# A change to a kernel

A Trainium2 kernel in raw Bass. Each change is traced through the code before it is run; then its result is given, and at the end why.

## The inputs

The reference program's inputs, by name, type and shape:

~~~text
L0_attn_x: float32 [4, 1024, 1024]
L0_attn_Wq: float32 [1024, 1024]
L0_attn_Wv: float32 [1024, 1024]
L0_attn_Wg: float32 [1024, 1024]
L0_attn_Wo: float32 [1024, 1024]
L0_attn_beta: float32 [16]
L0_attn_ln_g: float32 [1024]
L0_attn_ln_b: float32 [1024]
L0_ffn_router_w: float32 [64, 1024]
L0_ffn_w1: float32 [64, 384, 1024]
L0_ffn_v1: float32 [64, 384, 1024]
L0_ffn_w2: float32 [64, 384, 1024]
~~~

## The kernel

This version passes the check below. Parts that the changes do not touch are left out, as marked.

~~~python
from contextlib import ExitStack
import numpy as np
import concourse.bass as bass
from concourse import mybir
F32 = mybir.dt.float32
F32R = mybir.dt.float32r
I32 = mybir.dt.int32
ALU = mybir.AluOpType
ACT = mybir.ActivationFunctionType
AX_X = mybir.AxisListType.X
P = 128
TB = 512
NT = TB // P
# ... lines 14 to 21 left out
def build(nc, x, proj_w, ew, router, lam_in, g_in, b_in, out, batches, seq, experts):
    D = x.shape[1]
    KC = D // P
    FF = ew.shape[3] * 4 // (KC * 2)
    FC = FF // P
    NTOK = batches * seq
    NB = NTOK // TB
    assert seq == 2 * TB and KC == 8 and experts == (NB - 2) * EPB + EARLY + 1 and experts <= SEL
    PW = ew.shape[3]
    PK = KC // 4
    assert PW == PK * 2 * FF == FC * (D // 2)
    XW = D + SEL
    HT = 2 * TB * batches
    NPJ = 4 * KC
    RN = 1.0 / D
    ctx = ExitStack()
    with ctx:
        sem_of = {}
        def sem(name):
            sem_of[name] = ctx.enter_context(nc.semaphore(name))
            return sem_of[name]
        top = [0]
# ... lines 44 to 46 left out
        def place(name, shape, dt, at=None):
            size = int(np.prod(shape[1:])) * 4
            if at is None:
                at = top[0]
                top[0] += size
            assert at + size <= slab_bytes, (name, at, size)
            t = nc.alloc_sbuf_tensor_at(name, shape, dt, offset=slab_at + at, align_bytes=4)
            return t
        ident = place("ident", [P, P], F32)
# ... lines 56 to 67 left out
        col_hi = place("col_hi", [P, 2, NT], F32R)
        half = place("half", [P, 4], F32)
        xT_hi = place("xT_hi", [P, KC, TB], F32R)
        xT_lo = place("xT_lo", [P, KC, TB], F32R)
        at_y = top[0]
        yb = place("yb", [P, KC, TB], F32)
        z_lo = place("z_lo", [P, KC, TB], F32R, at_y)
        at_g = top[0]
        gb = place("gb", [P, KC, TB], F32)
        z_hi = place("z_hi", [P, KC, TB], F32R, at_g)
        pw_raw = place("pw_raw", [P, 2, KC, P], F32)
        pw_hi = place("pw_hi", [P, 2, KC, P], F32R)
        pw_lo = place("pw_lo", [P, 2, KC, P], F32R)
        st = place("st", [P, TB], F32)
        sq = place("sq", [P, TB], F32)
        y_sum = place("y_sum", [P, TB], F32)
        q_sum = place("q_sum", [P, TB], F32)
# ... lines 85 to 92 stand in the diff
        ew_lo = place("ew_lo", [P, 3, PW], F32R)
        xg = place("xg", [P, XW], F32)
        gT_hi = place("gT_hi", [P, KC, P], F32R)
        gT_lo = place("gT_lo", [P, KC, P], F32R)
        sh = place("sh", [P, FF], F32)
        hh = place("hh", [P, FF], F32)
        hT_hi = place("hT_hi", [P, FC, P], F32R)
        hT_lo = place("hT_lo", [P, FC, P], F32R)
        ys = place("ys", [P, D], F32)
        end_e = top[0]
        top[0] = at_e
        at_x = top[0]
        xt = place("xt", [P, 8, D], F32)
        pw2_hi = place("pw2_hi", [P, 2, KC, P], F32R, at_x)
        pw2_lo = place("pw2_lo", [P, 2, KC, P], F32R, at_x + 2 * KC * P * 4)
        rt_hi = place("rt_hi", [P, 2, KC, P], F32R)
        rt_lo = place("rt_lo", [P, 2, KC, P], F32R)
        keys = place("keys", [P, HT // 2], F32)
        key_base = place("key_base", [P, HT // 2], F32)
        key_iota = place("key_iota", [P, HT // 2], I32, top[0] - HT * 4)
# ... lines 113 to 125 left out
        rs = place("rs", [P, 2, NT], F32)
        sm = place("sm", [P, 2, NT], F32)
        nmr = place("nmr", [P, 2, NT], F32)
        top8 = place("top8", [P, 8], F32)
        ln2 = place("ln2", [P, 2, KC], F32)
        ln2_hi = place("ln2_hi", [P, 2, KC], F32R)
        ln6 = place("ln6", [P, KC, P], F32)
        l1 = place("l1", [P, SLOTS], F32)
        l2 = place("l2", [SEL, 2 * SLOTS], F32)
        lf = place("lf", [SEL, SLOTS], F32)
        ka = place("ka", [P, SEL], I32)
        kb = place("kb", [P, SEL], I32)
        kc = place("kc", [P, SEL], I32)
        assert top[0] <= slab_bytes, top[0]
        psX = ctx.enter_context(nc.psum_tensor("psX", [P, 2, TB], F32))
        psH = ctx.enter_context(nc.psum_tensor("psH", [P, 2, TB], F32))
        psY = ctx.enter_context(nc.psum_tensor("psY", [P, 2, TB], F32))
# ... lines 143 to 148 stand in the diff
        s_vconst = sem("s_vconst")
        s_lam = sem("s_lam")
        s_rhi, s_rlo = sem("s_rhi"), sem("s_rlo")
        s_xld = [sem(f"s_xld{u}") for u in range(8)]
        s_xst = [sem(f"s_xst{u}") for u in range(8)]
        s_wst = sem("s_wst")
        s_spare = sem("s_spare")
        s_x0, s_x1 = sem("s_x0"), sem("s_x1")
        s_rw = sem("s_rw")
        s_clear = sem("s_clear")
        s_bn = sem("s_bn")
        s_nm = sem("s_nm")
# ... lines 161 to 166 stand in the diff
        s_shf = sem("s_shf")
        s_ex = sem("s_ex")
        s_tk = sem("s_tk")
        s_wm = sem("s_wm")
        s_mT = sem("s_mT")
        s_key = sem("s_key")
        s_ext = sem("s_ext")
        s_l1 = sem("s_l1")
        s_l2 = sem("s_l2")
        s_mrg = sem("s_mrg")
        s_lf = sem("s_lf")
        s_lfT = sem("s_lfT")
        s_ix = sem("s_ix")
        s_pw = [sem(f"s_pw{u}") for u in range(2)]
        s_pwhi, s_pwlo = sem("s_pwhi"), sem("s_pwlo")
        s_pj = sem("s_pj")
        s_vq = sem("s_vq")
        s_go = sem("s_go")
        s_car = sem("s_car")
        s_st0 = sem("s_st0")
        s_sq = sem("s_sq")
        s_sum0 = sem("s_sum0")
        s_sum = sem("s_sum")
        s_smm = sem("s_smm")
        s_col = sem("s_col")
        s_rsy = sem("s_rsy")
        s_tT = sem("s_tT")
        s_t6 = sem("s_t6")
        s_ln = sem("s_ln")
        s_lnT = sem("s_lnT")
        s_l6 = sem("s_l6")
        s_sh = sem("s_sh")
        s_t = sem("s_t")
        s_z = sem("s_z")
        s_zhi, s_zlo = sem("s_zhi"), sem("s_zlo")
# ... lines 202 to 208 stand in the diff
        s_ewu = sem("s_ewu")
        s_gi = sem("s_gi")
        s_g = sem("s_g")
        s_w = sem("s_w")
        s_gT = sem("s_gT")
        s_ghi, s_glo = sem("s_ghi"), sem("s_glo")
        s_si = sem("s_si")
        s_hh = sem("s_hh")
        s_hT = sem("s_hT")
        s_hhi, s_hlo = sem("s_hhi"), sem("s_hlo")
        s_ys = sem("s_ys")
        s_sci = sem("s_sci")
        s_sc = sem("s_sc")
        s_passed = sem("s_passed")
        N_PAR = 3
        NTILE = NTOK // P
# ... lines 225 to 247 left out
        def each_out(eng, last, body):
            if last:
# ... lines 250 to 263 left out
        def bank_of(k):
            return psY if k == 2 else psA if k == 3 else psX if k % 2 == 0 or k >= NTILE - KC else psH
# ... lines 266 to 268 left out
        def wait_alone(eng, semaphore, value):
            eng.wait_ge(semaphore, value)
            eng.sem_inc(s_passed, 1)
        block = ctx.enter_context(nc.Block())
        @block.sync
        def _(sp):
            def load_x(k):
                sp.dma_start(xt[:, k % 8, :], x[bass.ds(k * P, P), :]).then_inc(s_xld[k % 8], 16)
            def load_proj(j, r, known=False):
                if not known:
                    sp.wait_ge(s_pwlo, NPJ * j + r - 1)
                sp.dma_start(pw_raw[:, r % 2, :, :].rearrange("p k c -> p (k c)"),
                             proj_w[r, :, :]).then_inc(s_pw[r % 2], 16)
            def copy_x(i):
                sp.dma_start(out[bass.ds(i * P, P), :], x[bass.ds(i * P, P), :]
                             ).then_inc(s_x0 if i < NT else s_x1, 16)
            def store_w(q):
                wait_alone(sp, s_wm, q + 1)
                for s in range(NT):
# ... lines 288 to 293 stand in the diff
                                 ).then_inc(s_xst[(k + 1) % 8], 16)
                if 8 <= k + 7 < NTILE:
                    sp.wait_ge(s_xst[(k - 1) % 8], 16 * ((k - 1) // 8 + 1))
                    wait_alone(sp, s_pT, k)
                    load_x(k + 7)
                if k % NT == 0 and k >= 2 * NT:
                    store_w(k // NT - 2)
            def load_piece(e, c, n_prev=None):
# ... lines 302 to 309 stand in the diff
            def load_first(e):
# ... lines 311 to 318 stand in the diff
            load_proj(0, 1, True)
            sp.dma_start(r_raw[:, :, :], router).then_inc(s_rw, 16)
            for k in range(NT, 2 * NT):
                load_x(k)
            sp.dma_start(lam[:, :], lam_in).then_inc(s_par, 16)
            sp.dma_start(ln_g[:, :], g_in).then_inc(s_par, 16)
            sp.dma_start(ln_b[:, :], b_in).then_inc(s_par, 16)
            for k in range(-1, 2):
                router_step(k)
            load_proj(0, 2)
            router_step(2)
            load_proj(0, 3)
            router_step(3)
            for p in range(2 * KC):
                for k in tiles_under(p)[0]:
                    router_step(k)
                load_proj(0, p + 4)
                for k in tiles_under(p)[1]:
                    router_step(k)
                if 8 <= p < 8 + NT:
                    copy_x(p - 8)
            for m in range(KC):
# ... lines 341 to 351 stand in the diff
                    store_w(NB - 1)
                next_xn(0, mm)
                for w in range(2):
                    load_proj(0, 3 * KC + 2 * mm + w + 4)
                for i in range(2):
                    copy_x(copied + 2 * mm + i)
            copied += KC
            for mm in range(KC // 2):
                for a in range(2, 6):
                    load_proj(1, 4 * mm + a + 2)
                    copy_x(copied + 5 * mm + a - 2)
                copy_x(copied + 5 * mm + 4)
            assert copied + 5 * KC // 2 == NTILE
            sp.wait_ge(s_l1, SLOTS // 8)
            sp.dma_start(l2[:, SLOTS:2 * SLOTS], l1[SEL:2 * SEL, :]).then_inc(s_l2, 16)
            for m in range(2, KC + 2):
                load_proj(1, 2 * KC + m + 2)
            for mm in range(KC // 2):
# ... lines 370 to 376 stand in the diff
                if mm > 0:
                    load_rest(mm)
                for w in range(2):
                    load_proj(1, 3 * KC + 2 * mm + w + 4)
                if mm == 0:
                    load_rest(0)
                    load_first(1)
                else:
                    load_first(mm + 1)
            def run(j, e0, last):
                def vq(mm):
                    for a in range(2, 6):
                        if a == 4:
                            load_rest(e0 + mm + 1)
                        sp.wait_ge(s_pwlo, n1(j, mm, a) + 1)
                        sp.dma_start(pw_raw[:, a % 2, :, :].rearrange("p k c -> p (k c)"),
                                     proj_w[4 * mm + a + 2, :, :]).then_inc(s_pw[a % 2], 16)
                    load_first(e0 + mm + 2)
                each_vq(sp, vq)
                for m in range(2, KC + 2):
                    sp.wait_ge(s_pwlo, ng(j, m) + 1)
                    sp.dma_start(pw_raw[:, m % 2, :, :].rearrange("p k c -> p (k c)"),
# ... lines 399 to 408 left out
                def outp(mm, loads, splits):
                    if not last:
                        next_xn(j, mm)
                    load_rest(e0 + 7 + mm)
                    for w in range(2, 4):
                        if loads:
                            sp.wait_ge(s_pwlo, n2(j, mm, w) + 1)
                            sp.dma_start(pw_raw[:, w % 2, :, :].rearrange("p k c -> p (k c)"),
# ... lines 417 to 419 left out
                each_out(sp, last, outp)
            phases(sp, run)
        @block.gpsimd
        def _(pool):
            pool.sem_inc(s_sum, 1)
            pool.memset(ident[:, :], 0.0).then_inc(s_const, 1)
            pool.wait_ge(s_const, 1)
            pool.affine_select(out=ident[:, :], in_=ident[:, :], compare_op=ALU.not_equal, fill=1.0, base=0,
# ... lines 428 to 454 left out
            def gather(e):
                pool.tensor_copy(g_idx[:, :], idx[:, bass.ds(e, 1)]).then_inc(s_gi, 1)
                wait_alone(pool, s_gi, e + 1)
                pool.indirect_dma_start(xg[:, :], None, scratch,
                                        bass.IndirectOffsetOnAxis(ap=g_idx[:, 0:1], axis=0)
# ... lines 460 to 464 left out
            def scatter(e, adds):
                wait_alone(pool, s_sc, 16 * (e + 1))
                wait_alone(pool, s_acc, 16 * (adds + 2))
                pool.tensor_copy(s_idx[:, :], idx[:, bass.ds(e, 1)]).then_inc(s_sci, 1)
                pool.wait_ge(s_sci, e + 1)
                wait_alone(pool, s_ys, e + 1)
                pool.indirect_dma_start(out, bass.IndirectOffsetOnAxis(ap=s_idx[:, 0:1], axis=0),
# ... lines 472 to 485 left out
            def z_lo_of(j, m):
                pool.wait_ge(s_zhi, KC * j + m + 1)
                pool.tensor_tensor(z_lo[:, m, :], yb[:, m, :], z_hi[:, m, :].bitcast(F32),
                                   ALU.subtract).then_inc(s_zlo, 1)
            def add_out(j, mm):
                wait_alone(pool, s_go, 16 * j + 8 + 2 * mm + 2 + 2)
                pool.dma_start(out[bass.ds(j * TB, TB), bass.ds(mm * 2 * P, 2 * P)]
                               .rearrange("(t p) c -> p t c", p=P), ot[:, bass.ds((mm % 2) * NT, NT), :],
# ... lines 494 to 508 left out
                z_lo_of(0, m)
            pool.wait_ge(s_x0, 16 * NT)
            for mm in range(KC // 2):
                wait_alone(pool, s_acc, 16 * (mm + 2))
                add_out(0, mm)
            wait_alone(pool, s_smm, 1)
            clear_sums(1)
            for mm in range(KC // 2):
                for h in range(2):
                    add_sums(1, mm, h)
            inv_std_y(1)
            for m in range(KC - 1):
                z_lo_of(1, m)
            pool.wait_ge(s_x1, 16 * (NTILE - NT))
            for mm in range(KC // 2):
                if mm == 0:
                    pool.wait_ge(s_ix, 5)
# ... lines 526 to 532 stand in the diff
                    scatter(mm - 1, KC // 2 + mm)
                    gather_next(mm)
                    wait_alone(pool, s_sc, 16 * (mm + 1))
                add_out(1, mm)
                if mm == 0:
                    gather_next(0)
            def run(j, e0, last):
                wait_alone(pool, s_smm, j)
                clear_sums(j)
                def vq(mm):
                    add_sums(j, mm, 0)
                    scatter(e0 + mm, 4 * j)
                    gather_next(e0 + mm + 1)
                    add_sums(j, mm, 1)
                each_vq(pool, vq)
                inv_std_y(j)
                scatter(e0 + 4, 4 * j)
# ... lines 550 to 556 left out
                    scatter(e0 + 6 + mm, 4 * j + mm)
                    if splits:
                        gather_next(e0 + 7 + mm)
                    wait_alone(pool, s_sc, 16 * (e0 + 6 + mm + 2))
                    add_out(j, mm)
                each_out(pool, last, outp)
            phases(pool, run)
            scatter(experts - 1, 4 * NB)
            pool.wait_ge(s_sc, 16 * (experts + 1))
        @block.scalar
        def _(act):
            act.sem_inc(s_go, 2)
            def normalize(k):
                act.wait_ge(s_nm, group_of(k) + 1)
                c = slice(k % NT, k % NT + 1)
                act.activation(xt[:, k % 8, :], xt[:, k % 8, :], ACT.Identity, bias=nmr[:, k // NT % 2, c],
                               scale=rs[:, k // NT % 2, c]).then_inc(s_xn, 1)
            def turned_hi(k):
# ... lines 575 to 580 stand in the diff
            def logits_lo(q):
                act.wait_ge(s_rt, q + 1)
                act.activation(lg_lo[:, q % 2, :, :], psY[:, q % 2, :].rearrange("p (s e) -> p s e", e=2 * SEL)
                               [:, :, SEL:2 * SEL], ACT.Copy).then_inc(s_lgl, 1)
            def router_step(k):
                if k % NT == 2 and k > 2 * NT or k == NT + 3:
                    exp_of(k // NT - 1)
                turned_hi(k)
                if k + 1 < NTILE:
                    normalize(k + 1)
                if k % NT == 1 and k > 2 * NT or k == NT + 2:
                    logits_lo(k // NT - 1)
            def proj_hi(n, slot, hf, used, dst=pw_hi):
                act.wait_ge(s_pw[slot], 16 * (hf + 1))
                if used is not None:
                    act.wait_ge(s_pj, used)
                act.activation(dst[:, slot, :, :], pw_raw[:, slot, :, :], ACT.Copy).then_inc(s_pwhi, 1)
            def piece_hi(e, c, used=True):
# ... lines 599 to 601 left out
                act.activation(ew_hi[:, c % 3, :], ew_raw[:, c % 3, :], ACT.Copy).then_inc(s_ewhi, 1)
            def silu_h(e):
                act.wait_ge(s_ewu, PIECES * e + 4)
                act.activation(sh[:, :], psH[:, 0, 0:FF], ACT.Silu).then_inc(s_si, 1)
            def hT_hi_of(e):
                act.wait_ge(s_hT, e + 1)
                act.activation(hT_hi[:, :, :].rearrange("p f c -> p (f c)"), psX[:, 0, 0:FF],
                               ACT.Copy).then_inc(s_hhi, 1)
            def y_out(e, part=None):
# ... lines 611 to 613 left out
                for h in range(2) if part is None else (part,):
                    wait_alone(act, s_ewu, PIECES * e + 5 + h)
                    o = act.activation(ys[:, h * TB:(h + 1) * TB], psY[:, h, :], ACT.Copy,
                                       scale=w_tab[:, bass.ds(e, 1)])
                if part != 0:
                    o.then_inc(s_ys, 1)
            def gT_hi_of(e):
                wait_alone(act, s_g, 16 * (e + 1))
                act.activation(w_tab[:, bass.ds(e, 1)], xg[:, bass.ds(e + D, 1)], ACT.Copy).then_inc(s_w, 1)
                act.wait_ge(s_gT, e + 1)
                act.activation(gT_hi[:, :, :], chunks(psX), ACT.Copy).then_inc(s_ghi, 1)
# ... lines 625 to 635 left out
            def rows6(j):
                act.wait_ge(s_tT, j + 1)
                act.activation(tok6T[:, :], psH[:, 1, :], ACT.Copy).then_inc(s_t6, 1)
            def z_hi_of(j, m):
                act.wait_ge(s_z, KC * j + m + 1)
                act.activation(z_hi[:, m, :], yb[:, m, :], ACT.Copy).then_inc(s_zhi, 1)
            def out_copy(j, mm, w):
# ... lines 643 to 645 left out
                for t in (2 * w, 2 * w + 1):
                    o = act.activation(ot[:, bass.ds((mm % 2) * NT + t, 1), :].rearrange("p a c -> p (a c)"), psA[:, w, (t % 2) * 2 * P:(t % 2 + 1) * 2 * P], ACT.Copy,
# ... lines 648 to 659 left out
            act.activation(r_hl[:, :, 0:SEL], r_raw[:, :, :], ACT.Copy).then_inc(s_rhi, 1)
# ... lines 661 to 663 left out
            for p in range(2 * KC):
# ... lines 665 to 673 left out
                if p == 1:
                    act.wait_ge(s_lnT, 1)
                    act.activation(ln6T[:, :, :], chunks(psX), ACT.Copy).then_inc(s_l6, 1)
            square(0, KC // 2 - 1, 1)
            for m in range(KC):
                proj_next(0, 2 * KC + m + 2)
                gate(0, m)
                router_step(NTILE - KC + m)
                if m == 1:
                    rows6(0)
                if m == 2:
                    z_hi_of(0, 0)
                if m >= 2:
                    z_hi_of(0, m - 1)
            z_hi_of(0, KC - 1)
            def out_weights(mm):
                for w in range(2):
                    r = 3 * KC + 2 * mm + w
# ... lines 692 to 701 stand in the diff
                    logits_lo(NB - 1)
                take_xT(0, mm)
                out_copy(0, mm, 0)
                if mm == 0:
                    exp_of(NB - 1)
                out_copy(0, mm, 1)
            for mm in range(KC // 2):
                proj_next(1, 4 * mm + 2)
                proj_next(1, 4 * mm + 3)
                square(1, mm, 0)
                proj_next(1, 4 * mm + 4)
                proj_next(1, 4 * mm + 5)
                square(1, mm, 1)
            for m in range(KC):
                proj_next(1, 2 * KC + m + 2)
                gate(1, m)
                if m == 1:
# ... lines 719 to 750 left out
            def run_out(j, e, mm, splits, last):
                hT_hi_of(e)
                if not last:
# ... lines 754 to 769 left out
            def run(j, e0, last):
                def vq(mm):
                    e = e0 + mm
                    S = lambda a: proj_hi(None, a % 2, half1(j, mm, a), n1(j, mm, a) - 1)
# ... lines 774 to 832 left out
                each_out(act, last, lambda mm, loads, splits: run_out(j, e0 + 6 + mm, mm, splits, last))
# ... lines 834 to 837 left out
        def _(dve):
            dve.sem_inc(s_vq, 2)
            dve.memset(half[:, :], -0.5).then_inc(s_vconst, 1)
            def stats_tile(k):
                dve.wait_ge(s_xld[k % 8], 16 * (k // 8 + 1))
                for i in range(2):
                    o = dve.bn_stats(bn[:, k // NT % 2, k % NT, i, :], xt[:, k % 8, i * TB:(i + 1) * TB])
                if k == tiles_of(group_of(k))[-1]:
                    o.then_inc(s_bn, 1)
            def stats_of(g):
                wait_alone(dve, s_bn, 3 * g + 1)
                h, c = tiles_of(g)[0] // NT % 2, slice(tiles_of(g)[0] % NT, tiles_of(g)[-1] % NT + 1)
                for k in tiles_of(g):
                    o = dve.bn_aggr(mv[:, h, k % NT, :], bn[:, h, k % NT, :, :].rearrange("p a b -> p (a b)"))
                o.then_inc(s_bn, 1)
                dve.wait_ge(s_bn, 3 * g + 2)
                dve.tensor_scalar(ve[:, h, c], mv[:, h, c, 1], EPS, None, ALU.add).then_inc(s_bn, 1)
            def shift_of(g):
                dve.wait_ge(s_rs, g + 1)
                h, c = tiles_of(g)[0] // NT % 2, slice(tiles_of(g)[0] % NT, tiles_of(g)[-1] % NT + 1)
                dve.scalar_tensor_tensor(nmr[:, h, c], mv[:, h, c, 0], -1.0, rs[:, h, c], ALU.mult,
                                         ALU.mult).then_inc(s_nm, 1)
            def low(k):
                dve.wait_ge(s_phi, k + 1)
                c = slice(k * P, (k + 1) * P)
                dst, hi = (xT_lo[:, :, c], xT_hi[:, :, c]) if k < NT else (rt_lo[:, k % 2, :, :],
                                                                         rt_hi[:, k % 2, :, :])
                dve.tensor_tensor(dst, chunks(bank_of(k)), hi.bitcast(F32), ALU.subtract).then_inc(s_plo, 1)
            def take_logits(q):
                dve.wait_ge(s_lgl, q + 1)
                dve.tensor_tensor(lg[:, :, :], psY[:, q % 2, :].rearrange("p (s e) -> p s e", e=2 * SEL)
                                  [:, :, 0:SEL], lg_lo[:, q % 2, :, :], ALU.add).then_inc(s_tk, 1)
            def top8_of(q):
                E = experts
                own = lambda i: dve.wait_ge(s_tk, TKS * q + i)
                own(1)
                for s in range(NT):
                    o = dve.max(m8[:, s, :], lg[:, s, 0:E])
                o.then_inc(s_tk, 1)
                own(2)
                dve.tensor_tensor(shf[:, :, :], lg[:, :, :], m8[:, :, 0:1].to_broadcast([P, NT, SEL]),
                                  ALU.subtract).then_inc(s_shf, 1)
                for s in range(NT):
                    o = dve.match_replace(rep[:, s, 0:E], m8[:, s, :], lg[:, s, 0:E], NEG)
                o.then_inc(s_tk, 1)
                own(3)
                dve.tensor_scalar(mk[:, :, q % 2 * SEL:q % 2 * SEL + E], rep[:, :, 0:E], NEG, None,
# ... lines 885 to 907 left out
            def router_step(k):
                if k % NT == NT - 1 and k + 1 < NTILE:
                    shift_of(group_of(k + 1))
                low(k)
                if k + 5 < NTILE:
                    stats_tile(k + 5)
                if k % NT == 2 and k + 2 < NTILE:
# ... lines 915 to 922 left out
            def find8(src, into, n, steps, copied):
                dve.max(top8[0:src.shape[0], :], src).then_inc(steps, 1)
                dve.wait_ge(steps, 2 * n + 1)
                dve.tensor_copy(into[:, bass.ds(n * 8, 8)], top8[0:src.shape[0], :]).then_inc(copied, 1)
# ... lines 927 to 929 left out
            def proj_lo(n, slot, dst=(pw_hi, pw_lo)):
                dve.wait_ge(s_pwhi, n + 1)
                dve.tensor_tensor(dst[1][:, slot, :, :], pw_raw[:, slot, :, :], dst[0][:, slot, :, :].bitcast(F32),
                                  ALU.subtract).then_inc(s_pwlo, 1)
            def piece_lo(e, c):
                dve.wait_ge(s_ewhi, PIECES * e + c + 1)
                dve.tensor_tensor(ew_lo[:, c % 3, :], ew_raw[:, c % 3, :], ew_hi[:, c % 3, :].bitcast(F32),
                                  ALU.subtract).then_inc(s_ewlo, 1)
            def hidden(e):
                dve.wait_ge(s_si, e + 1)
                dve.tensor_tensor(hh[:, :], psH[:, 1, 0:FF], sh[:, :], ALU.mult).then_inc(s_hh, 1)
# ... lines 941 to 944 left out
            def hT_lo_of(e):
                dve.wait_ge(s_hhi, e + 1)
                dve.tensor_tensor(hT_lo[:, :, :].rearrange("p f c -> p (f c)"), psX[:, 0, 0:FF],
                                  hT_hi[:, :, :].rearrange("p f c -> p (f c)").bitcast(F32),
                                  ALU.subtract).then_inc(s_hlo, 1)
            def gT_lo_of(e):
                dve.wait_ge(s_ghi, e + 1)
                dve.tensor_tensor(gT_lo[:, :, :], chunks(psX), gT_hi[:, :, :].bitcast(F32),
                                  ALU.subtract).then_inc(s_glo, 1)
            def scan(j, mm, h):
# ... lines 955 to 957 left out
                dve.tensor_tensor_scan(st[:, :], lam[:, bass.ds(m, 1)].to_broadcast([P, TB]), psA[:, 0, :],
                                       start[:, bass.ds(m, 1)], ALU.mult, ALU.add).then_inc(s_vq, 1)
            def times_q(j, mm, h):
# ... lines 961 to 964 left out
                dve.tensor_copy(carry[:, bass.ds(m, 1)], st[:, TB - 1:TB]).then_inc(s_car, 1)
            def shift_in(j, m):
                dve.wait_ge(s_sh, KC * j + m + 1)
                ps = psH if isinstance(j, int) and j == 0 else psY
# ... lines 969 to 974 left out
            def token_var(j):
                own = lambda i: dve.wait_ge(s_col, CS * j + i)
                dve.wait_ge(s_smm, j + 1)
                dve.tensor_scalar(col[:, 0:2, :], psH[:, 0, 0:2 * NT].rearrange("p (i t) -> p i t", t=NT),
# ... lines 979 to 982 left out
                dve.tensor_tensor(col[:, 2, :], col[:, 1, :], col[:, 2, :], ALU.subtract).then_inc(s_col, 1)
                own(3)
                dve.tensor_scalar(col[:, 3, :], col[:, 2, :], 0.0, EPS, ALU.max, ALU.add).then_inc(s_col, 1)
            def token_six(j):
# ... lines 987 to 990 left out
                dve.tensor_copy(col_hi[:, :, :], col[:, 0:2, :]).then_inc(s_col, 1)
                own(6)
                six = tok6[:, :, 0:6].rearrange("p t (i r) -> p i t r", r=3)
                hi = col_hi[:, :, :].bitcast(F32)
                for r in range(2):
                    dve.tensor_copy(six[:, :, :, r], hi)
                dve.tensor_tensor(six[:, :, :, 2], col[:, 0:2, :], hi, ALU.subtract).then_inc(s_col, 1)
            def lo_z7(j):
                dve.wait_ge(s_zhi, KC * (j + 1))
                dve.tensor_tensor(z_lo[:, KC - 1, :], yb[:, KC - 1, :], z_hi[:, KC - 1, :].bitcast(F32),
                                  ALU.subtract).then_inc(s_zlo7, 1)
            def starts(j):
                dve.wait_ge(s_car, KC * j + 1)
                dve.tensor_scalar(start[:, :], carry[:, :], keep[:, bass.ds(j, 1)], None,
                                  ALU.mult).then_inc(s_st0, 1)
                wait_alone(dve, s_st0, j + 1)
# ... lines 1007 to 1013 stand in the diff
                dve.wait_ge(s_par, 16 * N_PAR)
                dve.tensor_scalar(ln2[:, 0, :], ln_g[:, :], -1.0, None, ALU.mult)
                dve.tensor_copy(ln2[:, 1, :], ln_b[:, :]).then_inc(s_ln, 1)
                dve.wait_ge(s_ln, 1)
                dve.tensor_copy(ln2_hi[:, :, :], ln2[:, :, :]).then_inc(s_ln, 1)
                dve.wait_ge(s_ln, 2)
                six = ln6[:, :, 0:6].rearrange("p k (i r) -> p i k r", r=3)
                hi = ln2_hi[:, :, :].bitcast(F32)
                for r in (0, 2):
                    dve.tensor_copy(six[:, :, :, r], hi)
                dve.tensor_tensor(six[:, :, :, 1], ln2[:, :, :], hi, ALU.subtract).then_inc(s_ln, 1)
            stats_tile(0)
            stats_tile(1)
            stats_of(0)
            stats_tile(2)
            shift_of(0)
# ... lines 1030 to 1049 left out
            dve.tensor_tensor(r_hl[:, :, SEL:2 * SEL], r_raw[:, :, :], r_hl[:, :, 0:SEL].bitcast(F32),
                              ALU.subtract).then_inc(s_rlo, 1)
# ... lines 1052 to 1076 left out
            for m in range(KC):
                proj_lo(ng(0, m + 2), m % 2)
                if m == 0:
                    token_var(0)
                    router_step(NTILE - KC)
                    token_six(0)
                if m in (1, 2):
                    router_step(NTILE - KC + m)
# ... lines 1085 to 1094 left out
                if m > 2:
                    router_step(NTILE - KC + m)
# ... lines 1097 to 1193 left out
            def run_out(j, e, mm, splits, last):
                hT_lo_of(e)
                if not last:
# ... lines 1197 to 1207 left out
            def run(j, e0, last):
                starts(j)
                def vq(mm):
                    e = e0 + mm
                    S = lambda a: proj_lo(n1(j, mm, a), a % 2)
# ... lines 1213 to 1265 left out
                gate_in(j, 7)
                piece_lo(e + 2, 3)
                lo_z7(j)
                piece_lo(e + 2, 4)
                piece_lo(e + 2, 5)
                hidden(e + 2)
                each_out(dve, last, lambda mm, loads, splits: run_out(j, e0 + 6 + mm, mm, splits, last))
            phases(dve, run)
            hT_lo_of(experts - 1)
        @block.tensor
        def _(pe):
            def three(dst, l_hi, l_lo, r_hi_, r_lo_, first, last):
                pe.matmul(dst, l_hi, r_hi_, start=first, stop=False)
                pe.matmul(dst, l_hi, r_lo_, start=False, stop=False)
                return pe.matmul(dst, l_lo, r_hi_, start=False, stop=last)
            pe.wait_ge(s_const, 2)
            def turn_tile(k):
# ... lines 1283 to 1290 stand in the diff
                o.then_inc(s_pT, 1)
            def logits(k):
                q, s = k // NT, k % NT
                pe.wait_ge(s_plo, k + 1)
                if k == 0:
                    pe.wait_ge(s_rlo, 1)
                if s == 0 and q >= 2:
                    pe.wait_ge(s_tk, TKS * (q - 2) + 1)
                    if q % 2 == 1:
                        pe.wait_ge(s_key, q // 2)
                for c in range(KC):
                    for i in range(2):
                        t = (xT_hi, xT_lo)[i][:, c, k * P:(k + 1) * P] if k < NT else (rt_hi, rt_lo)[i][:, k % 2, c, :]
                        o = pe.matmul(psY[:, q % 2, s * 2 * SEL:(s + 1) * 2 * SEL], t, r_hl[:, c, :],
                                      start=c == 0 and i == 0, stop=c == KC - 1 and i == 1)
                if s == NT - 1:
                    o.then_inc(s_rt, 1)
            def masks_turn(b):
                pe.wait_ge(s_tk, TKS * (2 * b + 1) + 4)
                for s in range(NT):
                    o = pe.transpose(psY[:, 1, s * P:(s + 1) * P], mk[:, s, :], ident[:, :])
                o.then_inc(s_mT, 1)
            def router_step(k):
                if k < NTILE:
# ... lines 1315 to 1326 left out
            def proj(n, bank, slot, hi, lo, inside=()):
                pe.wait_ge(s_pwlo, n + 1)
                for k in range(KC):
# ... lines 1330 to 1332 left out
                    o = three(psA[:, bank, :], pw_hi[:, slot, k, :], pw_lo[:, slot, k, :], hi[:, k, :],
                              lo[:, k, :], k == 0, k == KC - 1)
                o.then_inc(s_pj, 1)
            def vq_proj(j, mm, a, inside=()):
# ... lines 1337 to 1339 left out
                proj(n1(j, mm, a), a % 2, a % 2, xT_hi, xT_lo, inside)
            def g_proj(j, m):
# ... lines 1342 to 1345 left out
                proj(ng(j, m), m % 2, m % 2, xT_hi, xT_lo)
# ... lines 1347 to 1364 left out
            def gather_turn(e):
                pe.wait_ge(s_g, 16 * (e + 1))
                for k in range(KC):
                    o = pe.transpose(psX[:, k // 4, (k % 4) * P:(k % 4 + 1) * P], xg[:, k * P:(k + 1) * P],
                                     ident[:, :])
                o.then_inc(s_gT, 1)
            def hidden_mm(e, parts=range(4)):
                for c in parts:
# ... lines 1373 to 1375 left out
                    for kk in range(PK):
                        k = PK * c + kk
                        for w in range(2):
                            cols = slice((2 * kk + w) * FF, (2 * kk + w + 1) * FF)
                            o = three(psH[:, w, 0:FF], gT_hi[:, k, :], gT_lo[:, k, :], ew_hi[:, c % 3, cols],
                                      ew_lo[:, c % 3, cols], k == 0, k == KC - 1)
                    o.then_inc(s_ewu, 1)
            def hidden_turn(e):
                pe.wait_ge(s_hh, e + 1)
                for f in range(FC):
                    o = pe.transpose(psX[:, 0, f * P:(f + 1) * P], hh[:, f * P:(f + 1) * P], ident[:, :])
                o.then_inc(s_hT, 1)
            def output_mm(e, halves=range(2)):
                for h in halves:
# ... lines 1390 to 1393 left out
                    for f in range(FC):
                        cols = slice(f * TB, (f + 1) * TB)
                        o = three(psY[:, h, :], hT_hi[:, f, :], hT_lo[:, f, :], ew_hi[:, c % 3, cols],
                                  ew_lo[:, c % 3, cols], f == 0, f == FC - 1)
                    o.then_inc(s_ewu, 1)
            def token_sums(j):
                pe.wait_ge(s_sum, KC * (j + 1) + 1)
                for i, t in enumerate((y_sum, q_sum)):
                    for s in range(NT):
                        o = pe.matmul(psH[:, 0, i * NT + s:i * NT + s + 1], t[:, s * P:(s + 1) * P],
                                      ones[:, 0:1], start=True, stop=True)
                o.then_inc(s_smm, 1)
            def token_turn(j):
                pe.wait_ge(s_col, CS * j + 7)
                for t in range(NT):
                    o = pe.transpose(psH[:, 1, t * P:(t + 1) * P], tok6[:, t, :], ident[:, :])
                o.then_inc(s_tT, 1)
            def shift(j, m):
                if m > 1:
                    pe.wait_ge(s_t, KC * j + m - 1)
# ... lines 1414 to 1425 stand in the diff
            for p in range(2 * KC):
                vq_proj(0, p // 4, p % 4, tiles_under(p)[0])
                for k in tiles_under(p)[1]:
                    if k == NT + 2:
                        pe.wait_ge(s_l6, 1)
                    router_step(k)
                if p == 1:
                    pe.wait_ge(s_ln, 3)
                    pe.wait_ge(s_plo, NT + 1)
                    for k in range(KC):
                        o = pe.transpose(psX[:, k // 4, (k % 4) * P:(k % 4 + 1) * P], ln6[:, k, :], ident[:, :])
                    o.then_inc(s_lnT, 1)
            pe.wait_ge(s_plo, NTILE - KC)
            for m in range(KC):
                g_proj(0, m)
                if m == 0:
                    token_sums(0)
                elif m > 2:
                    shift(0, m - 1)
                router_step(NTILE - KC + m)
                if m == 1:
                    token_turn(0)
                elif m == 2:
                    pe.wait_ge(s_t6, 1)
                    shift(0, 0)
                    shift(0, 1)
            shift(0, KC - 1)
            for mm in range(KC // 2):
                if mm == 1:
                    masks_turn(NB // 2 - 1)
                weights = (pw2_hi, pw2_lo) if mm % 2 else (pw_hi, pw_lo)
                out_proj(0, mm, 0, (0,), weights)
# ... lines 1458 to 1466 stand in the diff
                for a in range(4):
                    vq_proj(1, mm, a)
            for m in range(KC):
                g_proj(1, m)
                if m == 0:
                    token_sums(1)
                elif m == 1:
                    token_turn(1)
                elif m == 2:
                    pe.wait_ge(s_t6, 2)
                    shift(1, 0)
                    shift(1, 1)
                else:
                    shift(1, m - 1)
            shift(1, KC - 1)
            pe.wait_ge(s_lf, 1 + SLOTS // 8)
            pe.transpose(psX[:, 0, 0:SEL], lf[:, :], ident[0:SEL, 0:SEL]).then_inc(s_lfT, 1)
            out_proj(1, 0, 0, (0,), ks=range(KC - 2))
            out_proj(1, 0, 1, (0,), ks=range(KC - 2))
# ... lines 1486 to 1511 stand in the diff
                out_proj(j, mm, 1, (1,))
                hidden_mm(e + 1)
            run_out(1, 1, 2, False)
            run_out(1, 2, 3, False)
            def run(j, e0, last):
                wait_alone(pe, s_xlo, 4 * j)
                def vq(mm):
                    e = e0 + mm
                    vq_proj(j, mm, 0)
                    vq_proj(j, mm, 1)
                    hidden_turn(e)
                    vq_proj(j, mm, 2)
                    output_mm(e)
                    gather_turn(e + 1)
                    vq_proj(j, mm, 3)
                    hidden_mm(e + 1)
# ... lines 1528 to 1558 left out
                each_out(pe, last, lambda mm, loads, splits: run_out(j, e0 + 6 + mm, mm, last))
# ... lines 1560 to 1562 left out
def kernel(L0_attn_x, L0_attn_Wq, L0_attn_Wv, L0_attn_Wg, L0_attn_Wo, L0_attn_beta, L0_attn_ln_g,
# ... lines 1564 to 1566 left out
    B, S, D = L0_attn_x.shape
    E, F, _ = L0_ffn_w1.shape
    K, H = D // P, L0_attn_beta.shape[0]
    NB = B * S // TB
# ... lines 1571 to 1576 left out
    down = np.asarray(L0_ffn_w2).reshape(E, F // P, P, 2, D // 2).transpose(0, 3, 2, 1, 4).reshape(E, 2, P, -1)
# ... lines 1578 to 1581 left out
    beta = np.ascontiguousarray(np.repeat(np.asarray(L0_attn_beta), D // H).reshape(K, P).T)
    arrays = {
        "x": np.ascontiguousarray(np.asarray(L0_attn_x).reshape(B * S, D)), "proj_w": steps, "ew": ew,
# ... lines 1585 to 1587 left out
    aps = {n: nc.dram_tensor(n + "_dram", a.shape, F32, kind="ExternalInput").ap() for n, a in arrays.items()}
    out = nc.dram_tensor("out_dram", (B * S, D), F32, kind="ExternalOutput").ap()
# ... lines 1590 to 1592 left out
    return r.results[0]["out_dram"].reshape(B, S, D)
~~~

## The check

Each version is built for the chip and then run in the instruction-level simulator with its race detector on. The run must end, and the outputs must be finite and agree with the reference within bounds. A version can fail by a data race, a semaphore race, a deadlock, NaN or inf, wrong values, a read of memory that it has not written, or a refusal by the build. The simulator fills memory that was never written with NaN and refuses most reads of bytes that still belong to an earlier tile.

## Change 1, to the kernel above

~~~diff
--- before.py
+++ after.py
@@ -85,8 +85,10 @@
         tok6 = place("tok6", [P, NT, P], F32)
         tok6T = place("tok6T", [P, TB], F32R)
         ln6T = place("ln6T", [P, KC, P], F32R)
-        xn = place("xn", [P, D], F32)
+        xn = place("xn", [P, KC, P], F32)
+        at_o = top[0]
         ot = place("ot", [P, 2 * NT, 2 * P], F32)
+        xraw = place("xraw", [P, 2, KC, P], F32, at_o)
         at_e = top[0]
         ew_raw = place("ew_raw", [P, 3, PW], F32)
         ew_hi = place("ew_hi", [P, 3, PW], F32R)
@@ -143,6 +145,7 @@
         psA = ctx.enter_context(nc.psum_tensor("psA", [P, 2, TB], F32))
         chunks = lambda ps: ps[:, :, :].rearrange("p a (b c) -> p (a b) c", c=P)
         scratch = nc.dram_tensor("xn_scratch", (NTOK + P, XW), F32).ap()
+        turned = nc.dram_tensor("xn_turned", (NTOK // P + 1, P, D), F32).ap()
         unused = nc.dram_tensor("unused", (2, P, 4), F32).ap()
         s_par = sem("s_par")
         s_const = sem("s_const")
@@ -161,6 +164,8 @@
         s_rs = sem("s_rs")
         s_xn = sem("s_xn")
         s_pT = sem("s_pT")
+        s_praw = sem("s_praw")
+        s_tst = [sem(f"s_tst{u}") for u in range(2)]
         s_phi, s_plo = sem("s_phi"), sem("s_plo")
         s_rt = sem("s_rt")
         s_lgl = sem("s_lgl")
@@ -202,7 +207,6 @@
         s_zlo7 = sem("s_zlo7")
         s_acc = sem("s_acc")
         s_xnl = sem("s_xnl")
-        s_xT = sem("s_xT")
         s_xhi, s_xlo = sem("s_xhi"), sem("s_xlo")
         s_ew = [sem(f"s_ew{u}") for u in range(3)]
         s_ewhi, s_ewlo = sem("s_ewhi"), sem("s_ewlo")
@@ -288,6 +292,10 @@
                     sp.dma_start(scratch[bass.ds((NT * q + s) * P, P), D:XW],
                                  wt[:, q % 2, s, :]).then_inc(s_wst, 16)
             def router_step(k):
+                if k > NT:
+                    wait_alone(sp, s_praw, k - NT)
+                    sp.dma_start(turned[k - 1, :, :], xraw[:, (k - 1) % 2, :, :].rearrange("p k c -> p (k c)")
+                                 ).then_inc(s_tst[(k - 1) % 2], 16)
                 if k + 1 < NTILE:
                     wait_alone(sp, s_xn, k + 2)
                     sp.dma_start(scratch[bass.ds((k + 1) * P, P), 0:D], xt[:, (k + 1) % 8, :]
@@ -302,8 +310,9 @@
                 if n_prev is not None:
                     sp.wait_ge(s_ewlo, n_prev)
                 sp.dma_start(ew_raw[:, c % 3, :], ew[e, c, :, :]).then_inc(s_ew[c % 3], 16)
-            def load_xn(row):
-                sp.dma_start(xn[:, :], scratch[bass.ds(row, P), 0:D]).then_inc(s_xnl, 16)
+            def load_xn(tile):
+                sp.dma_start(xn[:, :, :].rearrange("p k c -> p (k c)"),
+                             turned[bass.ds(tile, 1), :, :].rearrange("a p c -> p (a c)")).then_inc(s_xnl, 16)
             def load_rest(e, cs=range(3)):
                 for c in cs:
                     load_piece(e, 3 + c, PIECES * e + 1 + c)
@@ -311,8 +320,8 @@
                 for c in range(3):
                     load_piece(e, c, PIECES * e - 2 + c)
             def next_xn(j, mm):
-                sp.wait_ge(s_xT, 4 * j + mm + 1)
-                load_xn((j + 1) * TB + (mm + 1) * P)
+                sp.wait_ge(s_xlo, 4 * j + mm + 1)
+                load_xn((j + 1) * NT + mm + 1)
             for k in range(NT):
                 load_x(k)
             load_proj(0, 0, True)
@@ -341,11 +350,14 @@
                 load_proj(0, 2 * KC + m + 4)
                 router_step(NTILE - KC + m)
             router_step(NTILE)
+            sp.dma_start(turned[NTILE, :, :], xt[:, 7, :]).then_inc(s_spare, 16)
             sp.dma_start(scratch[NTOK:NTOK + P, 0:D], xt[:, 7, :]).then_inc(s_spare, 16)
             sp.dma_start(scratch[NTOK:NTOK + P, D:XW], wt[:, 0, 0, :]).then_inc(s_spare, 16)
             for u in range(8):
                 sp.wait_ge(s_xst[u], 16 * (NTILE // 8))
-            load_xn(TB)
+            for u in range(2):
+                sp.wait_ge(s_tst[u], 16 * (NTILE - NT) // 2)
+            load_xn(NT)
             copied = NT
             for mm in range(KC // 2):
                 if mm == 1:
@@ -370,7 +382,7 @@
                 if mm == 0:
                     sp.wait_ge(s_ix, 5)
                     sp.wait_ge(s_wst, 16 * NTILE)
-                    sp.wait_ge(s_spare, 32)
+                    sp.wait_ge(s_spare, 48)
                     for c in range(3):
                         load_piece(0, c)
                 next_xn(1, mm)
@@ -526,7 +538,7 @@
                     pool.wait_ge(s_wst, 16 * NTILE)
                     for u in range(8):
                         pool.wait_ge(s_xst[u], 16 * (NTILE // 8))
-                    pool.wait_ge(s_spare, 32)
+                    pool.wait_ge(s_spare, 48)
                     gather(0)
                     wait_alone(pool, s_acc, 16 * (KC // 2 + 2))
                 else:
@@ -575,6 +587,10 @@
                 act.wait_ge(s_pT, k + 1)
                 dst = xT_hi[:, :, k * P:(k + 1) * P] if k < NT else rt_hi[:, k % 2, :, :]
                 act.activation(dst, chunks(bank_of(k)), ACT.Copy).then_inc(s_phi, 1)
+                if k >= NT:
+                    if k >= NT + 2:
+                        wait_alone(act, s_tst[k % 2], 16 * ((k - NT) // 2))
+                    act.activation(xraw[:, k % 2, :, :], chunks(bank_of(k)), ACT.Copy).then_inc(s_praw, 1)
             def exp_of(q):
                 act.wait_ge(s_shf, q + 1)
                 act.activation(ex[:, :, :], shf[:, :, :], ACT.Exp).then_inc(s_ex, 1)
@@ -692,10 +708,12 @@
                     proj_hi(None, w, r // 2, None if mm == 1 else n2(0, mm - 2, 1) + 1,
                             pw2_hi if mm % 2 else pw_hi)
             def take_xT(j, mm):
-                act.wait_ge(s_xT, 4 * j + mm + 1)
-                act.activation(xT_hi[:, :, bass.ds(mm * P, P)], chunks(psH), ACT.Copy).then_inc(s_xhi, 1)
+                act.wait_ge(s_xnl, 16 * (4 * j + mm + 1))
+                act.activation(xT_hi[:, :, bass.ds(mm * P, P)], xn[:, :, :], ACT.Copy).then_inc(s_xhi, 1)
             for u in range(4):
                 act.wait_ge(s_xst[u], 16 * (NTILE // 8))
+            for u in range(2):
+                act.wait_ge(s_tst[u], 16 * (NTILE - NT) // 2)
             for mm in range(KC // 2):
                 out_weights(mm + 1)
                 if mm == 0:
@@ -1007,7 +1025,7 @@
             def xT_lo_of(j, mm):
                 dve.wait_ge(s_xhi, 4 * j + mm + 1)
                 c = bass.ds(mm * P, P)
-                dve.tensor_tensor(xT_lo[:, :, c], chunks(psH), xT_hi[:, :, c].bitcast(F32),
+                dve.tensor_tensor(xT_lo[:, :, c], xn[:, :, :], xT_hi[:, :, c].bitcast(F32),
                                   ALU.subtract).then_inc(s_xlo, 1)
             def gain_rows():
                 dve.wait_ge(s_clear, 1)
@@ -1283,8 +1301,11 @@
                 pe.wait_ge(s_xn, k + 1)
                 if k >= NTILE - KC:
                     pe.wait_ge(s_plo, k)
+                    pe.wait_ge(s_praw, k - NT)
                 elif k >= NT:
                     pe.wait_ge(s_plo, k - 1)
+                    if k >= NT + 2:
+                        pe.wait_ge(s_praw, k - 1 - NT)
                 for c in range(KC):
                     o = pe.transpose(bank_of(k)[:, c // 4, (c % 4) * P:(c % 4 + 1) * P],
                                      xt[:, k % 8, c * P:(c + 1) * P], ident[:, :])
@@ -1414,12 +1435,6 @@
                 ps = psH if isinstance(j, int) and j == 0 else psY
                 pe.matmul(ps[:, m % 2, :], ln6T[:, m, :], tok6T[:, :], start=True, stop=True
                           ).then_inc(s_sh, 1)
-            def xn_turn(j, mm):
-                pe.wait_ge(s_xnl, 16 * (4 * j + mm + 1))
-                for k in range(KC):
-                    o = pe.transpose(psH[:, k // 4, (k % 4) * P:(k % 4 + 1) * P],
-                                     xn[:, k * P:(k + 1) * P], ident[:, :])
-                o.then_inc(s_xT, 1)
             for k in range(NT):
                 turn_tile(k)
             pe.wait_ge(s_plo, NT)
@@ -1458,9 +1473,6 @@
                 if mm == 0:
                     router_step(NTILE)
                 out_proj(0, mm, 0, (1,), weights)
-                if mm > 0:
-                    pe.wait_ge(s_xlo, mm)
-                xn_turn(0, mm)
                 out_proj(0, mm, 1, weights=weights)
             wait_alone(pe, s_xlo, 4)
             for mm in range(KC // 2):
@@ -1486,26 +1498,20 @@
             out_proj(1, 0, 0, (0,), ks=range(KC - 2, KC))
             out_proj(1, 0, 1, (0,), ks=range(KC - 2, KC))
             out_proj(1, 0, 0, (1,))
-            xn_turn(1, 0)
             out_proj(1, 0, 1, (1,))
             pe.wait_ge(s_ix, 5)
             gather_turn(0)
             out_proj(1, 1, 0)
-            pe.wait_ge(s_xlo, 5)
             hidden_mm(0)
             out_proj(1, 1, 1, (0,))
             hidden_turn(0)
-            xn_turn(1, 1)
             output_mm(0)
             gather_turn(1)
             out_proj(1, 1, 1, (1,))
-            pe.wait_ge(s_xlo, 6)
             hidden_mm(1)
             def run_out(j, e, mm, last):
                 out_proj(j, mm, 0)
                 hidden_turn(e)
-                if not last:
-                    xn_turn(j, mm)
                 out_proj(j, mm, 1, (0,))
                 output_mm(e)
                 gather_turn(e + 1)
~~~

### Trace

1. Hunks in order.
- `xn` becomes [P,KC,P]. `xraw` is laid at `at_o`, on top of `ot`.
- New DRAM `turned` has 33 tiles. New semaphores are `s_praw` and `s_tst[0..1]`; `s_xT` goes.
- SP `router_step` stores `xraw` to `turned[k-1]`.
- `load_xn` reads `turned` by tile, and `next_xn` waits `s_xlo`.
- A third spare store and an initial wait on `s_tst` are added, and the spare constants become 48 on SP and Pool.
- ACT `turned_hi` makes a second copy out of PSUM. `take_xT` reads `xn` on `s_xnl`, and ACT waits on all of `s_tst` before the output phase.
- DVE `xT_lo_of` reads `xn`.
- PE `turn_tile` gains `s_praw` waits. `xn_turn`, its calls and three `s_xlo` waits go.

2. Sizes. `assert copied + 5*KC//2 == NTILE` with `copied` = 4+8 gives NTILE = 32 and NB = 8. `ot` is 8·256·4 = 8192 bytes and `xraw` is 2·8·128·4 = 8192 bytes. `place` with `at` leaves `top` alone, so nothing grows. `xn` stays at 4096 bytes.

3. Which tiles are stored? SP steps k = 5..32 store tiles 4..31 under `if k > NT`, so 28 stores, 14 per parity. `16 * (NTILE - NT) // 2` = 224 = 16·14. At k = 5 the wait is `s_praw` 1, which is tile 4. At k = 32 it is 28, which is tile 31. The counts agree.

4. `xraw` reuse. At k = 6 ACT waits `s_tst[0]` ≥ 16, the store of tile 4. At k = 7 it waits `s_tst[1]` ≥ 16, tile 5. At k = 31 it waits 16·13, with tiles 5..29 of that parity numbering 13. The store of tile k is issued only after the raw copy of k, which follows that wait. One semaphore therefore never has two stores in flight, and the mixed-count hazard of the Trainium skill's DMA page does not arise.

5. `ot` over `xraw`. The first printed writer of `ot` is `out_copy(0, 0, 0)`. ACT passes both 224 waits before the `mm` loop, so every store has finished reading.

6. Does the tile-row arithmetic stay in bounds? First load: tile 4. `next_xn(0, mm)` gives 5..8, `next_xn(1, 0)` gives 9, and `next_xn(6, 3)` gives 7·4+4 = 32. Tile 32 is written by `turned[NTILE, :, :]` from `xt[:, 7, :]`, and SP passes `s_spare` 48 before any j = 1 load. Three stores of 16 make 48. Slot 7 is later overlaid by the expert buffers. Their loads follow the same wait on SP, and Pool's gather waits 48 as well. No unwritten read.

7. Layout. `chunks(bank)` is [P, (chunk), c]. `xraw` holds it as [P,KC,P], the store flattens k and c, and `load_xn` refills `xn` the same way. `"a p c -> p (a c)"` merges a size-1 dimension with c, giving [P, D]. The value in `xn` is what `psH` used to hold after the transpose.

8. PSUM overwrite by the next tile. For k = 6 PE waits `s_praw` ≥ 1 (tile 4, `psX`). For k = 7 it waits 2 (tile 5, `psH`). For k = 23 it waits 18 (tile 21). From k = 24 every tile uses `psX`, and the wait `k - NT` covers tile k-1. Tiles 4 and 5 follow tiles that have no raw copy.

9. The other writers of those banks. At p == 1 PE transposes `ln6` into `psX` after `s_ln` ≥ 3 and `s_plo` ≥ 5, while the raw copy of tile 4 also reads `psX`. Is it done? `turn_tile(5)` waits `s_xn` ≥ 6, and ACT increments that in `normalize(5)`, after `turned_hi(4)` in its strict FIFO. So the copy is covered if tile 5 comes earlier on PE. `tiles_under` is left out. The wait `if k == NT + 2: pe.wait_ge(s_l6, 1)` shows tile 6 comes after p = 1, and 20 tiles over 16 projections make tiles 4 and 5 in the first two the natural split. This is not closed by a printed line.

10. `token_sums(0)` writes `psH` after `s_plo` 24, with the raw copy of tile 23 possibly outstanding. It also waits `s_sum` ≥ 9, whose last addition needs `square(0, KC // 2 - 1, 1)`. ACT issues that after all p-loop tiles. Ordered by that chain.

11. Two readers at once. After `s_phi`, DVE's `low(k)` reads the bank while ACT's raw copy reads the same one, and no wait separates them. The Trainium skill's PSUM page says even a ScalarE read beside a VectorE read of one bank and quadrant raises a collision on silicon. As memory accesses, though, two reads do not conflict, and values stay right where only overlaps with a write are reported. This stays a real risk for the check.

12. `xT_hi` overwrite without the PE transpose. `take_xT(0, 0)` used to be behind `xn_turn`, itself after `g_proj(0, 7)`. Now ACT waits only for `s_xnl`. ACT has already executed `gate(0, 7)` and `z_hi_of(0, KC - 1)`, which consume the result of `g_proj(0, 7)`. All reads of `xT` are finished by then. DVE's low half waits `s_xhi`.

13. `xn` overwrite. `next_xn` waits `s_xlo` ≥ 4j+mm+1. DVE's subtraction follows `s_xhi`, so both readers are past. `s_xnl` increments are separated by the same chain.

14. Two of the removed `s_xlo` waits, 5 and 6, protected `psH` from `hidden_mm`. Before `hidden_mm(0)`, `psH` was last used by `token_sums(1)` and `token_turn(1)`. Their readers are covered by `s_col` and by `pe.wait_ge(s_t6, 2)`. Before `hidden_mm(1)`, `hidden_turn(0)` waits `s_hh`, which follows both `psH` reads.

15. Can ACT and SP block each other? `turned_hi(k)` needs SP's step k-1, which needs `s_xn` ≥ k from `normalize(k-1)`, made in ACT step k-2. `store_w(q)` sits at SP step 4q+8, and ACT step 4q+10 needs to be past it. `exp_of(q)` runs at ACT step 4q+6 (7 for q = 0). DVE can still go through step 4q+10, since `s_phi` precedes the new wait; its `stats_tile` at 4q+11 already needed SP step 4q+9. No cycle there.

16. `next_xn(0, 0)` now waits for DVE before loading weights r = 28, 29. ACT uses those in `out_weights(2)` at mm = 1, after `take_xT(0, 0)` at mm = 0. The place of `xT_lo_of(0, 0)` in DVE's loop is left out. For j = 1, DVE's `piece_lo(0, 3)` needs PE's `hidden_mm(0)`, which previously waited `s_xlo` 5, so the low half comes earlier. In `run_out`, ACT and DVE both branch on `if not last:` directly after the `hT` copy, before anything SP loads later.

17. Weighing. Slots, counts, rows and overlays agree on the printed lines. The riskiest new access is the raw copy out of `psX`/`psH`. The `s_praw` waits in `turn_tile` close it against later tiles, and the `s_xn` wait for tile 5 probably closes it against the `ln6` transposes. If it fails, the first suspect is a PSUM conflict from step 11 or 9, then a stall from the later `s_xlo` wait. The forecast is a pass.

Verdict before the run: it passes the check (chance of passing: 66 in 100).

### Result

The version failed with a data race.

~~~text
PsumBankConflict: PSUM bank conflict (core 0): DVE READ(psX) and the earlier Activation READ(psX) both use PSUM bank 0, partitions 0-31, and nothing orders them: the earlier instruction is Activation instruction #14 and engine DVE is only synchronized with Activation instructions through #13.
Prior Instruction I-2215 : ACT Activation out=[dt.float32@xraw_82_set:[[2048, 128], [1, 1024]]] in=[dt.float32@psX_set:[[1024, 128], [1, 1024]], 0, 1, 0] func=ActivationFunctionType.Copy  update:S[s_praw]++1
Current Instruction I-4262 : DVE TensorTensor wait:S[s_phi]>=5 out=[dt.float32r@rt_lo_98_set:[[2048, 128], [1, 1024]]] in=[dt.float32@psX_set:[[1024, 128], [1, 1024]], dt.float32@rt_hi_97_set:[[2048, 128], [1, 1024]]] op=AluOpType.subtract  update:S[s_plo]++1
~~~

## Trying a fix

Step 11 found it: DVE's I-4262, `low(4)` released by `s_phi` >= 5, and ACT's I-2215, the raw copy of tile 4, both read `psX` bank 0. The subtraction must also wait for `s_praw`; for tile k that count is k - NT + 1.

~~~diff
--- before.py
+++ after.py
@@ -878,4 +878,6 @@
             def low(k):
                 dve.wait_ge(s_phi, k + 1)
+                if k >= NT:
+                    dve.wait_ge(s_praw, k - NT + 1)
                 c = slice(k * P, (k + 1) * P)
                 dst, hi = (xT_lo[:, :, c], xT_hi[:, :, c]) if k < NT else (rt_lo[:, k % 2, :, :],
~~~

Both bank reads become ordered for tiles 4 to 31. `s_plo` >= NT + 1 now also covers tile 4's raw copy before the `ln6` transposes. The new risk is a stall: `low(4q+10)` indirectly needs `store_w(q)` at SP step 4q+8, hence `s_wm`. Its producer is left out, but exponentials come at ACT step 4q+6 or 4q+7, so it likely precedes. A pass is favoured, with hidden ordering faults possible. Chance of passing: 77 in 100.

The patched version passed the check.

The run confirms the cause and shows that the build does not stall; the patched version was not run on a chip. The patch cures the fault. It gives up the overlap of DVE's subtraction with the raw copy, so from tile 6 on DVE also waits behind the store of tile k-2. The `s_praw` waits in `turn_tile` are now implied by `s_plo`. That `s_wm` comes in time was a guess at left-out lines.

## Why change 1 failed

The rule is in the Trainium skill's page on PSUM: two different engines may not use one bank and quadrant at once, a ScalarE read beside a VectorE read included. Before the change, ACT's only read of the bank in `turned_hi` was the copy that signals `s_phi`, so DVE's wait covered it.

A chip would be at risk: the page measured `PSUM_COLLISION`, status 1004 and mostly wrong data for overlapping readers. Whether these two overlap on a chip is not run.

The trace in hindsight. Step 11 found the very pair and then weakened it with "two reads do not conflict, and values stay right where only overlaps with a write are reported". That was an assumption about the checker, set against the PSUM page the step had just cited. It kept the pair as a risk, and step 17 named it as a first suspect but still forecast a pass, although no printed line orders the pair for tiles 4 to 31.

Step 8 is right for PE's overwrite of the bank, which is all it asks; it does not bear on DVE's read. Step 9's doubt about the `ln6` transposes was not what fired, and in the patched version it is gone, because `low(4)` waits for the raw copy before it raises `s_plo`.

Step 15 rested on `s_phi` coming before the new wait, so that DVE could run ahead. The patched version takes that slack away, and its run ended all the same.

To carry over. When a second read of a PSUM bank is added after the instruction that signals another engine, check whether that engine's use of the bank, read or write, is ordered with it; on one bank and quadrant, two reads from ScalarE and VectorE conflict too.
